# A change to a kernel

A Trainium2 kernel in raw Bass for eight cores. Each change is traced through the code before it is run; then its result is given, and at the end why.

## The kernel

This version passes the check below. Parts that the changes do not touch are left out, as marked.

~~~python
from contextlib import ExitStack
import concourse.bass as bass
from concourse import mybir
F32 = mybir.dt.float32
F32R = mybir.dt.float32r
I32 = mybir.dt.int32
U32 = mybir.dt.uint32
ALU = mybir.AluOpType
ACT = mybir.ActivationFunctionType
AX = mybir.AxisListType.X
B, NUM_NUM, NUM_CAT, VOCAB = 2048, 13, 26, 1250
E, L, H = 64, 3, 2
F = NUM_NUM + NUM_CAT
D = E // H
SCALE = float(D) ** -0.5
P = 128
CORES = 8
PER_CORE = B // CORES
J = 3
T = 2
G = 2
TOK = J * F
QROWS = T * F
GROUP = T * J
GROUPS = -(-PER_CORE // GROUP)
CHUNKS = -(-GROUPS // G)
PAIRS = CHUNKS // 2
COLS = CHUNKS * G * T
MAIN = 17
SAMPLES = G * J
MAIN_ROWS = MAIN * SAMPLES
REST_ROWS = (NUM_CAT - MAIN) * SAMPLES
REST_ODD = P // 2
REST_ALL = REST_ODD + REST_ROWS
CAT_COLS = MAIN_ROWS + REST_ROWS
NUM_ROWS = NUM_NUM * SAMPLES
MAIN_IDX, REST_IDX = CHUNKS * T, PAIRS * T
PARTS = -(-GROUPS * J // P)
ROWS = -(-GROUPS * J // PARTS)
AHEAD, PAST = 3, 4
STEPS = range(-AHEAD, CHUNKS + PAST)
def groups_in(c):
    return min(G, GROUPS - c * G)
def recsys_attention(nc, num, cat, tables, w_key, w_val, wres_t, w_fin, b_fin, out):
    with ExitStack() as ctx:
        def sb(name, shape, dt=F32):
            return ctx.enter_context(nc.sbuf_tensor(name, shape, dt))
        def bank(name):
            return ctx.enter_context(nc.psum_tensor(name, [P, 512], F32))
        def sem(name):
            return ctx.enter_context(nc.semaphore(name))
        def each_layer(name, layers=L):
            return [sem(f"{name}{n}") for n in range(layers)]
# ... lines 54 to 67 left out
        res_parts = [sb(f"res_{part}", [P, L - 1, T, E], F32R) for part in ("hi", "lo")]
        out_parts = [sb(f"out_{part}", [P, H, T, F], F32R) for part in ("hi", "lo")]
        fin_b = sb("fin_b", [ROWS, 1])
        ident = sb("ident", [P, P])
        same = sb("same", [P, J])
        halves = sb("halves", [P, T])
        idx = MAIN_IDX + REST_IDX
        cat_sb = sb("cat_sb", [P, idx + 2], I32)
        cat_all = sb("cat_all", [P, idx + 2])
        cat_f, main_base, rest_base = cat_all[:, 0:idx], cat_all[:, idx:idx + 1], cat_all[:, idx + 1:]
        neg_f = sb("neg_f", [P, idx])
        row_main = sb("row_main", [P, CHUNKS, T], U32)
        row_rest = sb("row_rest", [P, PAIRS, T], U32)
        num_in = sb("num_in", [NUM_ROWS, CHUNKS * T + 2 * E])
        num_sb, num_w, num_b = num_in[:, 0:CHUNKS * T], num_in[:, CHUNKS * T:CHUNKS * T + E], num_in[:, CHUNKS * T + E:]
        tok_main = sb("tok_main", [MAIN_ROWS, CHUNKS, T, E])
        tok_rest = sb("tok_rest", [REST_ALL, PAIRS, T, E])
        tok_num = sb("tok_num", [NUM_ROWS, 2, T, E])
        tok_mul = sb("tok_mul", [NUM_ROWS, T, E])
        x_hi = [sb(f"x_hi{n}", [P, G, TOK], F32R) for n in range(L)]
        x_lo = [sb(f"x_lo{n}", [P, G, TOK], F32R) for n in range(L)]
        x_diag = [sb(f"x_diag{n}", [P, G, J, T, F]) for n in range(L)]
        x_end = sb("x_end", [P, G, J, F])
        keys = [sb(f"keys{n}", [P, G, J, H, F]) for n in range(L)]
        vals = [sb(f"vals{n}", [TOK, G, T, H, E]) for n in range(L - 1)]
        probs = [sb(f"probs{n}", [QROWS, G, H, J, F]) for n in range(L)]
        top = [sb(f"top{n}", [QROWS, G, J, H]) for n in range(L)]
        den = [sb(f"den{n}", [QROWS, G, H, J]) for n in range(L)]
        inv = [sb(f"inv{n}", [QROWS, G, H, J]) for n in range(L)]
        mix = [sb(f"mix{n}", [TOK, G * H, J, T, F]) for n in range(L - 1)]
        worth = sb("worth", [QROWS, H, G, J, F])
        gain = sb("gain", [QROWS, H, G, J, F])
        skip = sb("skip", [P, G, J, F])
        num_h = sb("num_h", [QROWS, H, G, J])
        part_h = sb("part_h", [QROWS, H, G, J])
        partial = sb("partial", [QROWS, CHUNKS * G, J])
        partial_skip = sb("partial_skip", [P, CHUNKS * G, J])
        z, size, ez, y = [sb(name, [ROWS, PARTS * T]) for name in ("z", "size", "ez", "y")]
        ps_key, ps_s, ps_t = bank("ps_key"), bank("ps_s"), bank("ps_t")
        ps_val, ps_worth = bank("ps_val"), bank("ps_worth")
        ps_y = [bank(f"ps_y{n}") for n in range(L - 1)]
        ps_x = bank("ps_x")
        kq_loaded = sem("kq_loaded")
        vo_loaded = sem("vo_loaded")
        res_loaded = sem("res_loaded")
        num_loaded = sem("num_loaded")
        fin_loaded = sem("fin_loaded")
        cat_loaded = sem("cat_loaded")
        res_zeroed = sem("res_zeroed")
        blank = sem("blank")
        masks_made = sem("masks_made")
        key_prod = sem("key_prod")
        val_prod = sem("val_prod")
        out_prod = sem("out_prod")
# ... lines 122 to 126 left out
        parts_made = sem("parts_made")
        idx_step = sem("idx_step")
        mul_done = sem("mul_done")
        num_ready = sem("num_ready")
        main_in = [sem(f"main_in{k}") for k in range(4)]
        rest_in = [sem(f"rest_in{k}") for k in range(2)]
        x_turned = sem("x_turned")
# ... lines 134 to 158 left out
        y_step = sem("y_step")
        written = sem("written")
        tab_rows = tables.rearrange("c v e -> (c v) e")
        mix_t = ps_t[0:TOK, :].rearrange("p (n q) -> p n q", q=P)
        last_l = L - 1
        KEYS_MADE, VALS_MADE, RES_MADE, OUT_MADE = 1, 2, 3, 4
        def chunks_at(i):
            return [i - lag if 0 <= i - lag < CHUNKS else None for lag in range(-AHEAD, PAST + 1)]
        def even(ng):
            return ng * TOK + ng * TOK % 2
        with nc.Block() as block:
            @block.sync
            def _(sp):
                sp.dma_start(cat_sb[:], cat).then_inc(cat_loaded, 16)
                sp.dma_start(val_in[:], w_val).then_inc(vo_loaded, 16)
                sp.dma_start(fin_in[:], w_fin).then_inc(fin_loaded, 16)
                sp.wait_ge(res_zeroed, 1)
                for t in range(T):
                    sp.dma_start(res_w[E * t:E * (t + 1), :, t, :], wres_t.rearrange("l i o -> i l o")).then_inc(res_loaded, 16)
                sp.wait_ge(y_step, 6)
                sp.dma_start(out, y[:]).then_inc(written, 16)
                sp.wait_ge(written, 16)
            @block.gpsimd
            def _(pool):
                def gather_main(c, t):
                    if c >= 4:
                        pool.wait_ge(x_turned, c - 3)
                    pool.indirect_dma_start(
                        out=tok_main[:, c, t, :], out_offset=None, in_=tab_rows,
                        in_offset=bass.IndirectOffsetOnAxis(ap=row_main[0:MAIN_ROWS, c, t:t + 1], axis=0),
                    ).then_inc(main_in[c % 4], 16)
                def gather_rest(m, t):
                    if m >= 2:
                        pool.wait_ge(x_turned, 2 * m - 3)
                    pool.indirect_dma_start(
                        out=tok_rest[:, m, t, :], out_offset=None, in_=tab_rows,
                        in_offset=bass.IndirectOffsetOnAxis(ap=row_rest[0:REST_ALL, m, t:t + 1], axis=0),
                    ).then_inc(rest_in[m % 2], 16)
                def gather_next(i, k):
                    m, odd = (i + 3) // 2, (i + 3) % 2
                    if 1 <= m < PAIRS:
                        if odd == 0:
                            if k < 2:
                                gather_main(2 * m, k)
                            else:
                                gather_rest(m, 0)
                        elif k == 0:
                            gather_rest(m, 1)
                        else:
                            gather_main(2 * m + 1, k - 1)
                def multiply_numbers(c):
                    if c:
                        pool.wait_ge(num_ready, c)
                    nc.gpsimd.tensor_tensor(
                        tok_mul[:], num_w.unsqueeze(1).to_broadcast([NUM_ROWS, T, E]),
                        num_sb[:, c * T:(c + 1) * T].unsqueeze(2).to_broadcast([NUM_ROWS, T, E]),
                        ALU.mult).then_inc(mul_done, 1)
                def add_bias(c):
                    pool.wait_ge(mul_done, c + 1)
                    if c >= 2:
                        pool.wait_ge(x_turned, c - 1)
                    nc.gpsimd.tensor_tensor(tok_num[:, c % 2], tok_mul[:],
                                            num_b.unsqueeze(1).to_broadcast([NUM_ROWS, T, E]), ALU.add).then_inc(num_ready, 1)
                def multiply_skip(c):
                    pool.wait_ge(diag_ready[last_l], c + 1)
                    if c:
                        pool.wait_ge(skip_summed, c)
                    ng = groups_in(c)
                    nc.gpsimd.tensor_tensor(skip[:, 0:ng].rearrange("p g j f -> p (g j) f"),
                                            x_end[:, 0:ng].rearrange("p g j f -> p (g j) f"),
                                            skip_w[:].unsqueeze(1).to_broadcast([P, ng * J, F]), ALU.mult).then_inc(skip_ready, 1)
                def multiply_worth(c):
                    pool.wait_ge(val_ready[last_l], c + 1)
                    pool.wait_ge(exp_ready[last_l], c + 1)
                    if c:
                        pool.wait_ge(num_done, c)
                    ng = groups_in(c)
                    nc.gpsimd.tensor_tensor(gain[:, :, 0:ng].rearrange("p h g j k -> p h g (j k)"),
                                            probs[last_l][:, 0:ng].rearrange("p g h j k -> p h g (j k)"),
                                            worth[:, :, 0:ng].rearrange("p h g j k -> p h g (j k)"), ALU.mult).then_inc(gain_ready, 1)
                nc.gpsimd.memset(res_w[:], 0.0).then_inc(res_zeroed, 1)
                nc.gpsimd.memset(ident[:], 0.0)
                nc.gpsimd.memset(same[:], 1.0).then_inc(blank, 1)
                pool.wait_ge(blank, 1)
                nc.gpsimd.affine_select(out=ident[:], in_=ident[:], compare_op=ALU.not_equal, fill=1.0, base=0,
                                        pattern=[[-1, P]], channel_multiplier=1)
                nc.gpsimd.affine_select(out=same[:], in_=same[:], compare_op=ALU.is_ge, fill=0.0, base=0,
                                        pattern=[[-F, J]], channel_multiplier=1).then_inc(blank, 1)
                pool.wait_ge(blank, 2)
                nc.gpsimd.affine_select(out=same[:], in_=same[:], compare_op=ALU.is_ge, fill=0.0, base=F - 1,
                                        pattern=[[F, J]], channel_multiplier=-1)
                for x in x_diag:
                    last = nc.gpsimd.memset(x[:], 0.0)
                last.then_inc(masks_made, 1)
                pool.wait_ge(idx_step, 5)
                for t in range(T):
                    gather_main(0, t)
                pool.wait_ge(idx_step, 6)
                for t in range(T):
                    gather_rest(0, t)
                pool.wait_ge(num_loaded, 16)
                multiply_numbers(0)
                add_bias(0)
                for t in range(T):
                    gather_main(1, t)
                for i in STEPS:
# ... lines 265 to 272 left out
                    if this is not None:
                        pool.wait_ge(sub_ready[0], this + 1)
                    gather_next(i, 2)
                    if past2 is not None:
                        multiply_worth(past2)
                for k in range(4):
                    pool.wait_ge(main_in[k], 16 * T * len(range(k, CHUNKS, 4)))
                for k in range(2):
                    pool.wait_ge(rest_in[k], 16 * T * len(range(k, PAIRS, 2)))
            @block.tensor
            def _(pe):
                def turn(c):
                    m, rest = c // 2, slice(c % 2 * REST_ODD, c % 2 * REST_ODD + REST_ROWS)
                    pe.wait_ge(main_in[c % 4], 16 * T * (c // 4 + 1))
                    pe.wait_ge(rest_in[m % 2], 16 * T * (m // 2 + 1))
                    pe.wait_ge(num_ready, c + 1)
                    if c:
                        pe.wait_ge(diag_ready[0], c)
                    nc.tensor.transpose(ps_x[:, 0:MAIN_ROWS], tok_main[:, c].rearrange("p t e -> p (t e)"),
                                        ident[0:MAIN_ROWS, 0:MAIN_ROWS])
                    nc.tensor.transpose(ps_x[:, MAIN_ROWS:CAT_COLS], tok_rest[rest, m].rearrange("p t e -> p (t e)"),
                                        ident[rest, rest])
                    nc.tensor.transpose(ps_x[:, CAT_COLS:CAT_COLS + NUM_ROWS], tok_num[:, c % 2].rearrange("p t e -> p (t e)"),
                                        ident[0:NUM_ROWS, 0:NUM_ROWS]).then_inc(x_turned, 1)
                def by_parts(out, w_parts, x_parts, stop=True):
                    for k, (w, x) in enumerate(((0, 0), (0, 1), (1, 0))):
                        last = nc.tensor.matmul(out, w_parts[w], x_parts[x], start=(k == 0), stop=(stop and k == 2), skip_group_check=True)
                    return last
                def flat(parts, *at):
                    names = "abcd"[:len(parts[0].shape) - 1 - len(at)]
                    return [x[(slice(None), *at)].rearrange(f"p {' '.join(names)} -> p ({' '.join(names)})") for x in parts]
                def x_parts(n, ng):
                    return [x[:].rearrange("p g x -> p (g x)")[:, 0:even(ng)] for x in (x_hi[n], x_lo[n])]
                def project_keys(n, c):
                    ng = groups_in(c)
                    high, low = x_parts(n, ng)
                    pe.wait_ge(hi_ready[n], c + 1)
# ... lines 310 to 318 left out
                def project_values(n, c):
                    for g in range(groups_in(c)):
                        last = by_parts(ps_val[0:TOK, g * T * H * E:(g + 1) * T * H * E], (x_hi[n][:, g, :], x_lo[n][:, g, :]),
                                        flat(val_parts, n))
                    last.then_inc(val_done[n], 1)
                def project_worth(c):
                    ng = groups_in(c)
                    for h in range(H):
                        last = by_parts(ps_worth[0:QROWS, h * G * TOK:h * G * TOK + even(ng)], flat(out_parts, h), x_parts(last_l, ng))
                    last.then_inc(val_done[last_l], 1)
                def turn_probs(n, c):
                    for g in range(groups_in(c)):
                        for h in range(H):
                            k = (g * H + h) * P
                            last = nc.tensor.transpose(ps_t[0:TOK, k:k + QROWS], probs[n][:, g, h, :, :].rearrange("p j k -> p (j k)"),
                                                       ident[0:QROWS, 0:QROWS])
                    last.then_inc(t_done[n], 1)
                def score(n, c):
                    for g in range(groups_in(c)):
                        for j in range(J):
                            k = (g * J + j) * H * F
                            last = nc.tensor.matmul(ps_s[0:QROWS, k:k + H * F], x_diag[n][:, g, j, :, :].rearrange("p t q -> p (t q)"),
                                                    keys[n][:, g, j, :, :].rearrange("p h k -> p (h k)"),
                                                    start=True, stop=True, skip_group_check=True)
                    last.then_inc(s_done[n], 1)
                def skip_into(n, c):
                    ng = groups_in(c)
                    by_parts(ps_y[n][:, 0:even(ng)], flat(res_parts, n), x_parts(n, ng), stop=False)
                def mix_values(n, c):
                    for g in range(groups_in(c)):
                        for h in range(H):
                            for t in range(T):
                                last = nc.tensor.matmul(ps_y[n][E * t:E * (t + 1), g * TOK:(g + 1) * TOK], vals[n][:, g, t, h, :],
                                                        mix[n][:, g * H + h, :, t, :],
                                                        start=False, stop=(h == H - 1), skip_group_check=True)
                    last.then_inc(y_done[n], 1)
                def wait(s, count):
                    if count > 0:
                        pe.wait_ge(s, count)
# ... lines 358 to 365 left out
                for h, ps in enumerate((ps_val, ps_worth)):
# ... lines 367 to 370 left out
                    nc.tensor.matmul(ps[0:E, (L - 1) * E:L * E], wo_sb[rows, L - 1, :], wv_sb[rows, L - 1, 0, :],
                                     start=True, stop=True, skip_group_check=True).then_inc(val_prod, 1)
                pe.wait_ge(masks_made, 1)
                turn(0)
# ... lines 375 to 379 left out
                nc.tensor.matmul(ps_s[:, H * F:(H + 1) * F], wres_sb, fin_w,
                                 start=True, stop=True, skip_group_check=True).then_inc(out_prod, 1)
                keys_taken = values_taken = turned_taken = (None, 0)
                scores_taken = (out_kept, 1)
                for i in STEPS:
# ... lines 385 to 451 left out
                    if this is not None:
                        pe.wait_ge(val_ready[0], this + 1)
                        pe.wait_ge(mix_ready[0], this + 1)
                        mix_values(0, this)
                pe.wait_ge(fin_done, CHUNKS)
                pe.wait_ge(diag_ready[0], CHUNKS)
                for part in range(PARTS):
                    rows = slice(part * ROWS, (part + 1) * ROWS)
                    for x, ones in ((partial, same[0:QROWS, 0:T]), (partial_skip, halves[:])):
                        last = nc.tensor.matmul(ps_x[0:ROWS, part * T:(part + 1) * T], x[:].rearrange("p s j -> p (s j)")[:, rows], ones,
                                                start=(x is partial), stop=(x is partial_skip), skip_group_check=True)
                last.then_inc(z_done, 1)
            @block.scalar
            def _(act):
                def copy(to, of):
                    return nc.scalar.activation(to, of, ACT.Copy)
                def tokens(ng, rows):
                    return ps_x[rows, 0:G * TOK].rearrange("p (f g j) -> p g j f", g=G, j=J)[:, 0:ng]
                def sums(n, ng, rows):
                    return ps_y[n - 1][rows, 0:ng * TOK].rearrange("p (g j f) -> p g j f", g=ng, j=J)
                def take_high(n, ng, x):
                    copy(x_hi[n][:, 0:ng].rearrange("p g (j f) -> p g j f", j=J), x).then_inc(hi_ready[n], 1)
                def take_halves(n, ng, xs):
                    for t, x in enumerate(xs):
                        last = copy(x_diag[n][E * t:E * (t + 1), 0:ng, :, t, :], x)
                    last.then_inc(diag_ready[n], 1)
                half_rows = [slice(E * t, E * (t + 1)) for t in range(T)]
                def take_x_high(c):
                    ng = groups_in(c)
                    act.wait_ge(x_turned, c + 1)
                    take_high(0, ng, tokens(ng, slice(0, P)))
                def take_x_halves(c):
                    ng = groups_in(c)
                    act.wait_ge(lo_ready[0], c + 1)
                    take_halves(0, ng, [tokens(ng, rows) for rows in half_rows])
                def take_y_high(n, c):
                    ng = groups_in(c)
                    act.wait_ge(y_done[n], c + 1)
                    take_high(n + 1, ng, sums(n + 1, ng, slice(0, P)))
                def take_y_halves(n, c):
                    ng = groups_in(c)
                    act.wait_ge(lo_ready[n + 1], c + 1)
                    if n + 1 == last_l:
                        if c:
                            act.wait_ge(skip_ready, c)
                        copy(x_end[:, 0:ng], sums(n + 1, ng, slice(0, P)))
                    take_halves(n + 1, ng, [sums(n + 1, ng, rows) for rows in half_rows])
                def take_keys(n, c):
                    ng = groups_in(c)
                    act.wait_ge(key_done[n], c + 1)
                    copy(keys[n][:, 0:ng].rearrange("p g j h k -> p h (g j) k"),
                         ps_key[:, 0:H * G * TOK].rearrange("p (h n k) -> p h n k", h=H, k=F)[:, :, 0:ng * J]).then_inc(key_ready[n], 1)
                def take_values(n, c):
                    ng = groups_in(c)
                    act.wait_ge(val_done[n], c + 1)
                    copy(vals[n][:, 0:ng].rearrange("p g t h e -> p (g t h e)"), ps_val[0:TOK, 0:ng * T * H * E]).then_inc(val_ready[n], 1)
                def take_worth(c):
                    ng = groups_in(c)
                    act.wait_ge(val_done[last_l], c + 1)
                    if c:
                        act.wait_ge(gain_ready, c)
                    copy(worth[:, :, 0:ng].rearrange("p h g j k -> p h (g j k)"),
                         ps_worth[0:QROWS, 0:H * G * TOK].rearrange("p (h x) -> p h x", h=H)[:, :, 0:ng * TOK]).then_inc(val_ready[last_l], 1)
                def spread(n, c, js=range(J)):
                    k = groups_in(c) * H
                    act.wait_ge(t_done[n], c + 1)
                    for j in js:
                        last = nc.scalar.activation(mix[n][:, 0:k, j, :, :].rearrange("p n t q -> p n (t q)"), mix_t[:, 0:k, 0:QROWS],
                                                    ACT.Copy, scale=same[0:TOK, j:j + 1])
                    if j == J - 1:
                        last.then_inc(mix_ready[n], 1)
                def exponentials(n, c):
                    ng = groups_in(c)
                    act.wait_ge(sub_ready[n], c + 1)
                    nc.scalar.activation(probs[n][:, 0:ng], probs[n][:, 0:ng], ACT.Exp, scale=SCALE).then_inc(exp_ready[n], 1)
                act.dma_start(key_in[:], w_key).then_inc(kq_loaded, 16)
                act.dma_start(num_in[:], num).then_inc(num_loaded, 16)
                act.dma_start(fin_b[:], b_fin).then_inc(fin_loaded, 16)
                act.wait_ge(key_kept, H)
# ... lines 531 to 581 left out
            def _(dve):
                def sums(n, c):
                    ng = groups_in(c)
                    dve.wait_ge(exp_ready[n], c + 1)
                    nc.vector.tensor_reduce(den[n][:, 0:ng], probs[n][:, 0:ng], AX, ALU.add).then_inc(den_ready[n], 1)
                def invert(n, c):
                    ng = groups_in(c)
                    dve.wait_ge(den_ready[n], c + 1)
                    nc.vector.reciprocal(inv[n][:, 0:ng], den[n][:, 0:ng]).then_inc(inv_ready[n], 1)
                def probabilities(n, c):
                    k = groups_in(c) * H * J
                    dve.wait_ge(inv_ready[n], c + 1)
                    whole = probs[n][:].rearrange("p g h j k -> p (g h j) k")[:, 0:k]
                    nc.vector.tensor_tensor(whole, whole,
                                            inv[n][:].rearrange("p g h j -> p (g h j)")[:, 0:k].unsqueeze(2).to_broadcast([QROWS, k, F]),
                                            ALU.mult).then_inc(p_ready[n], 1)
                def maxima(n, c):
                    dve.wait_ge(s_done[n], c + 1)
                    for g in range(groups_in(c)):
                        nc.vector.tensor_reduce(top[n][:, g].rearrange("p j h -> p (j h)"),
                                                ps_s[0:QROWS, g * J * H * F:(g + 1) * J * H * F].rearrange("p (r k) -> p r k", k=F),
                                                AX, ALU.max).then_inc(top_ready[n], 1)
                def subtract(n, c):
                    for g in range(groups_in(c)):
                        dve.wait_ge(top_ready[n], c * G + (g + 1))
                        last = nc.vector.tensor_tensor(
                            probs[n][:, g].rearrange("p h j k -> p j h k"),
                            ps_s[0:QROWS, g * J * H * F:(g + 1) * J * H * F].rearrange("p (j h k) -> p j h k", j=J, h=H),
                            top[n][:, g].unsqueeze(3).to_broadcast([QROWS, J, H, F]), ALU.subtract)
                    last.then_inc(sub_ready[n], 1)
                def low_part(n, c):
                    ng = groups_in(c)
                    dve.wait_ge(hi_ready[n], c + 1)
                    if n:
                        whole = ps_y[n - 1][:, 0:ng * TOK].rearrange("p (g j f) -> p g j f", g=ng, j=J)
                    else:
                        whole = ps_x[:, 0:G * TOK].rearrange("p (f g j) -> p g j f", g=G, j=J)[:, 0:ng]
                    nc.vector.tensor_tensor(x_lo[n][:, 0:ng].rearrange("p g (j f) -> p g j f", j=J), whole,
                                            x_hi[n][:, 0:ng].rearrange("p g (j f) -> p g j f", j=J), ALU.subtract).then_inc(lo_ready[n], 1)
                def skip_logits(c):
                    ng = groups_in(c)
                    dve.wait_ge(skip_ready, c + 1)
                    nc.vector.tensor_reduce(partial_skip[:, c * G:c * G + ng, :].rearrange("p g j -> p (g j)"),
                                            skip[:, 0:ng].rearrange("p g j f -> p (g j) f"), AX, ALU.add).then_inc(skip_summed, 1)
                def head_logits(c):
                    ng = groups_in(c)
                    dve.wait_ge(gain_ready, c + 1)
                    nc.vector.tensor_reduce(num_h[:, :, 0:ng], gain[:, :, 0:ng], AX, ALU.add).then_inc(num_done, 1)
                def head_means(c):
                    ng = groups_in(c)
                    dve.wait_ge(inv_ready[last_l], c + 1)
                    dve.wait_ge(num_done, c + 1)
                    nc.vector.tensor_tensor(part_h[:, :, 0:ng], num_h[:, :, 0:ng], inv[last_l][:, 0:ng].rearrange("p g h j -> p h g j"),
                                            ALU.mult).then_inc(part_done, 1)
                def add_heads(c):
                    ng = groups_in(c)
                    dve.wait_ge(part_done, c + 1)
                    nc.vector.tensor_tensor(partial[:, c * G:c * G + ng, :], part_h[:, 0, 0:ng], part_h[:, 1, 0:ng],
                                            ALU.add).then_inc(fin_done, 1)
                for x in (key_w, val_w, out_w, halves):
                    nc.vector.memset(x[:], 0.0)
                dve.wait_ge(cat_loaded, 16)
                nc.vector.tensor_copy(cat_all[:], cat_sb[:]).then_inc(idx_step, 1)
                dve.wait_ge(idx_step, 1)
                nc.vector.tensor_scalar(neg_f[:], cat_f, 0.0, float(VOCAB), ALU.is_lt, ALU.mult).then_inc(idx_step, 1)
                dve.wait_ge(idx_step, 2)
                nc.vector.tensor_tensor(neg_f[:], cat_f, neg_f[:], ALU.add).then_inc(idx_step, 1)
                dve.wait_ge(idx_step, 3)
                nc.vector.tensor_scalar(cat_f, neg_f[:], 0.0, float(VOCAB - 1), ALU.max, ALU.min).then_inc(idx_step, 1)
                dve.wait_ge(idx_step, 4)
                nc.vector.tensor_scalar(row_main[:].rearrange("p c t -> p (c t)"), cat_f[:, 0:MAIN_IDX], main_base, None,
                                        ALU.add).then_inc(idx_step, 1)
                nc.vector.tensor_scalar(row_rest[:].rearrange("p m t -> p (m t)"), cat_f[:, MAIN_IDX:], rest_base, None,
                                        ALU.add).then_inc(idx_step, 1)
                for x in (partial, partial_skip):
                    nc.vector.memset(x[:, GROUPS:, :], 0.0)
                for t in range(T):
                    nc.vector.memset(halves[E * t:E * (t + 1), t:t + 1], 1.0)
                for h, ps in enumerate((ps_key, ps_t)):
                    dve.wait_ge(key_prod, h + 1)
                    for t in range(T):
                        half = slice(E * t, E * (t + 1))
                        last = nc.vector.tensor_copy(key_w[half, :, h, t, :], ps[half, 0:L * E].rearrange("p (n x) -> p n x", n=L))
                    last.then_inc(key_kept, 1)
                for h, ps in enumerate((ps_val, ps_worth)):
                    dve.wait_ge(val_prod, h + 1)
                    for t in range(T):
                        half = slice(E * t, E * (t + 1))
                        last = nc.vector.tensor_copy(val_w[half, :, t, h, :], ps[half, 0:(L - 1) * E].rearrange("p (n x) -> p n x", n=L - 1))
                    last.then_inc(val_kept, 1)
                for h, ps in enumerate((ps_val, ps_worth)):
                    last = nc.vector.tensor_copy(mixed_w[:, h, :, :], ps[0:E, (L - 1) * E:L * E].unsqueeze(1).to_broadcast([E, T, E]))
                last.then_inc(mixed_kept, 1)
                def low_weights(k, whole, parts):
                    dve.wait_ge(hi_made, k)
                    nc.vector.tensor_tensor(parts[1][:], whole[:], parts[0][:], ALU.subtract).then_inc(parts_made, 1)
                low_weights(KEYS_MADE, key_w, key_parts)
                low_part(0, 0)
                low_weights(VALS_MADE, val_w, val_parts)
                dve.wait_ge(out_prod, 1)
                for t in range(T):
                    half = slice(E * t, E * (t + 1))
# ... lines 684 to 687 left out
                for i in STEPS:
# ... lines 689 to 722 left out
                    if ahead1:
                        low_part(0, ahead1)
                dve.wait_ge(fin_loaded, 16 * 2)
                dve.wait_ge(z_done, 1)
                nc.vector.tensor_scalar(z[:], ps_x[0:ROWS, 0:PARTS * T], fin_b[:, 0:1], None, ALU.add).then_inc(y_step, 1)
                dve.wait_ge(y_step, 1)
                nc.vector.scalar_tensor_tensor(out=size[:], in0=z[:], scalar=-1.0, in1=z[:], op0=ALU.mult, op1=ALU.max).then_inc(y_step, 1)
                dve.wait_ge(e_done, 1)
                nc.vector.tensor_scalar(y[:], ez[:], 1.0, None, ALU.add).then_inc(y_step, 1)
                nc.vector.scalar_tensor_tensor(out=z[:], in0=z[:], scalar=0.0, in1=ez[:], op0=ALU.is_ge,
                                               op1=ALU.max).then_inc(y_step, 1)
                dve.wait_ge(y_step, 3)
                nc.vector.reciprocal(size[:], y[:]).then_inc(y_step, 1)
                dve.wait_ge(y_step, 5)
                nc.vector.tensor_tensor(y[:], z[:], size[:], ALU.mult).then_inc(y_step, 1)
def kernel(**inputs):
    import numpy as np
    import concourse.bacc as bacc
    from concourse.bass_utils import run_bass_kernel_spmd as run
    a = {k.removeprefix("L0_rec_"): np.asarray(v) for k, v in inputs.items()}
    order = np.minimum(np.arange(COLS * J), PER_CORE - 1)
    def by_category(x):
        rows = x[order].reshape(CHUNKS, G, T, J, NUM_CAT).transpose(4, 1, 3, 0, 2).reshape(CAT_COLS, CHUNKS, T)
        main, rest = np.zeros((P, CHUNKS, T), np.int32), np.zeros((P, PAIRS, T), np.int32)
        main[:MAIN_ROWS] = rows[:MAIN_ROWS]
        rest[:REST_ROWS] = rows[MAIN_ROWS:, 0::2]
        rest[REST_ODD:REST_ALL] = rows[MAIN_ROWS:, 1::2]
        return np.concatenate([main.reshape(P, -1), rest.reshape(P, -1)], axis=1)
    def by_number(x):
        return np.ascontiguousarray(x[order].reshape(CHUNKS, G, T, J, NUM_NUM).transpose(4, 1, 3, 0, 2).reshape(NUM_ROWS, CHUNKS * T))
    fin = a["W_final"].reshape(F, E)
    shared = {
        "tables": a["cat_tables"],
        "w_key": np.stack([a["W_K"]] * T + [a["W_Q"]]).transpose(2, 1, 0, 3),
        "w_val": np.stack([a["W_V"]] * T + [a["W_O"].transpose(0, 2, 1)]).transpose(2, 1, 0, 3),
        "wres_t": a["W_Res"][:L - 1].transpose(0, 2, 1),
        "w_fin": np.concatenate([fin[NUM_NUM:].T, fin[:NUM_NUM].T] + [a["W_Res"][L - 1]] * T, axis=1),
        "b_fin": np.repeat(a["b_final"][None], ROWS, axis=0),
    }
    shared = {k: np.ascontiguousarray(v) for k, v in shared.items()}
    first_row = np.repeat(np.arange(NUM_CAT, dtype=np.int32) * VOCAB, SAMPLES)
    base = np.zeros((P, 2), np.int32)
    base[:MAIN_ROWS, 0] = first_row[:MAIN_ROWS]
    base[:REST_ROWS, 1] = base[REST_ODD:REST_ALL, 1] = first_row[MAIN_ROWS:]
    num_weights = np.concatenate([np.repeat(a[name], SAMPLES, axis=0) for name in ("W_num", "b_num")], axis=1)
    cores = []
    for c in range(CORES):
        mine = slice(c * PER_CORE, (c + 1) * PER_CORE)
        cores.append({"num": np.concatenate([by_number(a["r_num_features"][mine]), num_weights], axis=1),
                      "cat": np.concatenate([by_category(a["r_cat_features"][mine]), base], axis=1)} | shared)
    nc = bacc.Bacc("TRN2", target_bir_lowering=False, num_devices=CORES)
    args = [nc.dram_tensor(f"in_{name}", x.shape, mybir.dt.from_np(x.dtype), kind="ExternalInput").ap() for name, x in cores[0].items()]
    args.append(nc.dram_tensor("out_y", (ROWS, PARTS * T), F32, kind="ExternalOutput").ap())
    recsys_attention(nc, *args)
    r = run(nc, [{f"in_{k}": v for k, v in x.items()} for x in cores], core_ids=list(range(CORES)))
    def in_order(y):
        rows = np.asarray(y).reshape(ROWS, PARTS, T).transpose(1, 0, 2).reshape(-1, T)[:GROUPS * J]
        return rows.reshape(GROUPS, J, T).transpose(0, 2, 1).reshape(-1)[:PER_CORE]
    return np.ascontiguousarray(np.concatenate([in_order(x["out_y"]) for x in r.results]))
~~~

## The check

Each version is built for the chip and then run in the instruction-level simulator with its race detector on. The run must end, and the outputs must be finite and agree with the reference within bounds. A version can fail by a data race, a semaphore race, a deadlock, NaN or inf, wrong values, a read of memory that it has not written, or a refusal by the build. The simulator fills memory that was never written with NaN and refuses most reads of bytes that still belong to an earlier tile.

## Change 1, to the kernel above

~~~diff
--- before.py
+++ after.py
@@ -24,17 +24,17 @@
 GROUP = T * J
 GROUPS = -(-PER_CORE // GROUP)
 CHUNKS = -(-GROUPS // G)
-PAIRS = CHUNKS // 2
-COLS = CHUNKS * G * T
+NT = G * T
+COLS = CHUNKS * NT
+CAT_ROWS = J * NUM_CAT
+NUM_ROWS = J * NUM_NUM
 MAIN = 17
-SAMPLES = G * J
-MAIN_ROWS = MAIN * SAMPLES
-REST_ROWS = (NUM_CAT - MAIN) * SAMPLES
+MAIN_GROUP = MAIN * J
+REST_GROUP = CAT_ROWS - MAIN_GROUP
+MAIN_ROWS, REST_ROWS = G * MAIN_GROUP, G * REST_GROUP
 REST_ODD = P // 2
 REST_ALL = REST_ODD + REST_ROWS
-CAT_COLS = MAIN_ROWS + REST_ROWS
-NUM_ROWS = NUM_NUM * SAMPLES
-MAIN_IDX, REST_IDX = CHUNKS * T, PAIRS * T
+PAIRS = CHUNKS // 2
 PARTS = -(-GROUPS * J // P)
 ROWS = -(-GROUPS * J // PARTS)
 AHEAD, PAST = 3, 4
@@ -71,19 +71,17 @@
         ident = sb("ident", [P, P])
         same = sb("same", [P, J])
         halves = sb("halves", [P, T])
-        idx = MAIN_IDX + REST_IDX
-        cat_sb = sb("cat_sb", [P, idx + 2], I32)
-        cat_all = sb("cat_all", [P, idx + 2])
-        cat_f, main_base, rest_base = cat_all[:, 0:idx], cat_all[:, idx:idx + 1], cat_all[:, idx + 1:]
-        neg_f = sb("neg_f", [P, idx])
+        main_sb, rest_sb = [sb(name, [P, COLS], I32) for name in ("main_sb", "rest_sb")]
+        main_f, rest_f, neg_f = [sb(name, [P, COLS]) for name in ("main_f", "rest_f", "neg_f")]
+        base_sb, base_f = sb("base_sb", [P, 2], I32), sb("base_f", [P, 2])
         row_main = sb("row_main", [P, CHUNKS, T], U32)
         row_rest = sb("row_rest", [P, PAIRS, T], U32)
-        num_in = sb("num_in", [NUM_ROWS, CHUNKS * T + 2 * E])
+        num_in = sb("num_in", [G * NUM_ROWS, CHUNKS * T + 2 * E])
         num_sb, num_w, num_b = num_in[:, 0:CHUNKS * T], num_in[:, CHUNKS * T:CHUNKS * T + E], num_in[:, CHUNKS * T + E:]
         tok_main = sb("tok_main", [MAIN_ROWS, CHUNKS, T, E])
         tok_rest = sb("tok_rest", [REST_ALL, PAIRS, T, E])
-        tok_num = sb("tok_num", [NUM_ROWS, 2, T, E])
-        tok_mul = sb("tok_mul", [NUM_ROWS, T, E])
+        tok_num = sb("tok_num", [G * NUM_ROWS, 2, T, E])
+        tok_mul = sb("tok_mul", [G * NUM_ROWS, T, E])
         x_hi = [sb(f"x_hi{n}", [P, G, TOK], F32R) for n in range(L)]
         x_lo = [sb(f"x_lo{n}", [P, G, TOK], F32R) for n in range(L)]
         x_diag = [sb(f"x_diag{n}", [P, G, J, T, F]) for n in range(L)]
@@ -112,7 +110,11 @@
         res_loaded = sem("res_loaded")
         num_loaded = sem("num_loaded")
         fin_loaded = sem("fin_loaded")
-        cat_loaded = sem("cat_loaded")
+        main_loaded = sem("main_loaded")
+        rest_loaded = sem("rest_loaded")
+        base_loaded = sem("base_loaded")
+        idx_blank = sem("idx_blank")
+        base_made = sem("base_made")
         res_zeroed = sem("res_zeroed")
         blank = sem("blank")
         masks_made = sem("masks_made")
@@ -162,6 +164,7 @@
         mix_t = ps_t[0:TOK, :].rearrange("p (n q) -> p n q", q=P)
         last_l = L - 1
         KEYS_MADE, VALS_MADE, RES_MADE, OUT_MADE = 1, 2, 3, 4
+        MAIN_IDX_MADE, REST_IDX_MADE = 5, 10
         def chunks_at(i):
             return [i - lag if 0 <= i - lag < CHUNKS else None for lag in range(-AHEAD, PAST + 1)]
         def even(ng):
@@ -169,7 +172,19 @@
         with nc.Block() as block:
             @block.sync
             def _(sp):
-                sp.dma_start(cat_sb[:], cat).then_inc(cat_loaded, 16)
+                for g in range(G):
+                    rows, skip = slice(g * MAIN_GROUP, (g + 1) * MAIN_GROUP), g * T
+                    sp.dma_start(main_sb[rows, 0:COLS - skip], cat[0:MAIN_GROUP, skip:COLS]).then_inc(main_loaded, 16)
+                sp.wait_ge(idx_blank, 2)
+                for g in range(G):
+                    rows = slice(g * MAIN_GROUP, (g + 1) * MAIN_GROUP)
+                    sp.dma_start(base_sb[rows, 0:1], cat[0:MAIN_GROUP, COLS:], allow_slow_non_contiguous=True).then_inc(base_loaded, 16)
+                for odd in range(2):
+                    for g in range(G):
+                        first, skip = odd * REST_ODD + g * REST_GROUP, (odd * G + g) * T
+                        rows = slice(first, first + REST_GROUP)
+                        sp.dma_start(rest_sb[rows, 0:COLS - skip], cat[MAIN_GROUP:, skip:COLS]).then_inc(rest_loaded, 16)
+                        sp.dma_start(base_sb[rows, 1:2], cat[MAIN_GROUP:, COLS:], allow_slow_non_contiguous=True).then_inc(base_loaded, 16)
                 sp.dma_start(val_in[:], w_val).then_inc(vo_loaded, 16)
                 sp.dma_start(fin_in[:], w_fin).then_inc(fin_loaded, 16)
                 sp.wait_ge(res_zeroed, 1)
@@ -189,7 +204,7 @@
                     ).then_inc(main_in[c % 4], 16)
                 def gather_rest(m, t):
                     if m >= 2:
-                        pool.wait_ge(x_turned, 2 * m - 3)
+                        pool.wait_ge(x_turned, 2 * m - 2)
                     pool.indirect_dma_start(
                         out=tok_rest[:, m, t, :], out_offset=None, in_=tab_rows,
                         in_offset=bass.IndirectOffsetOnAxis(ap=row_rest[0:REST_ALL, m, t:t + 1], axis=0),
@@ -210,15 +225,15 @@
                     if c:
                         pool.wait_ge(num_ready, c)
                     nc.gpsimd.tensor_tensor(
-                        tok_mul[:], num_w.unsqueeze(1).to_broadcast([NUM_ROWS, T, E]),
-                        num_sb[:, c * T:(c + 1) * T].unsqueeze(2).to_broadcast([NUM_ROWS, T, E]),
+                        tok_mul[:], num_w.unsqueeze(1).to_broadcast([G * NUM_ROWS, T, E]),
+                        num_sb[:, c * T:(c + 1) * T].unsqueeze(2).to_broadcast([G * NUM_ROWS, T, E]),
                         ALU.mult).then_inc(mul_done, 1)
                 def add_bias(c):
                     pool.wait_ge(mul_done, c + 1)
                     if c >= 2:
                         pool.wait_ge(x_turned, c - 1)
                     nc.gpsimd.tensor_tensor(tok_num[:, c % 2], tok_mul[:],
-                                            num_b.unsqueeze(1).to_broadcast([NUM_ROWS, T, E]), ALU.add).then_inc(num_ready, 1)
+                                            num_b.unsqueeze(1).to_broadcast([G * NUM_ROWS, T, E]), ALU.add).then_inc(num_ready, 1)
                 def multiply_skip(c):
                     pool.wait_ge(diag_ready[last_l], c + 1)
                     if c:
@@ -250,10 +265,10 @@
                 for x in x_diag:
                     last = nc.gpsimd.memset(x[:], 0.0)
                 last.then_inc(masks_made, 1)
-                pool.wait_ge(idx_step, 5)
+                pool.wait_ge(idx_step, MAIN_IDX_MADE)
                 for t in range(T):
                     gather_main(0, t)
-                pool.wait_ge(idx_step, 6)
+                pool.wait_ge(idx_step, REST_IDX_MADE)
                 for t in range(T):
                     gather_rest(0, t)
                 pool.wait_ge(num_loaded, 16)
@@ -283,17 +298,18 @@
             def _(pe):
                 def turn(c):
                     m, rest = c // 2, slice(c % 2 * REST_ODD, c % 2 * REST_ODD + REST_ROWS)
+                    x = ps_x[:, 0:G * TOK].rearrange("p (g x) -> p g x", g=G)
                     pe.wait_ge(main_in[c % 4], 16 * T * (c // 4 + 1))
                     pe.wait_ge(rest_in[m % 2], 16 * T * (m // 2 + 1))
                     pe.wait_ge(num_ready, c + 1)
                     if c:
                         pe.wait_ge(diag_ready[0], c)
-                    nc.tensor.transpose(ps_x[:, 0:MAIN_ROWS], tok_main[:, c].rearrange("p t e -> p (t e)"),
+                    nc.tensor.transpose(x[:, :, 0:MAIN_GROUP], tok_main[:, c].rearrange("p t e -> p (t e)"),
                                         ident[0:MAIN_ROWS, 0:MAIN_ROWS])
-                    nc.tensor.transpose(ps_x[:, MAIN_ROWS:CAT_COLS], tok_rest[rest, m].rearrange("p t e -> p (t e)"),
+                    nc.tensor.transpose(x[:, :, MAIN_GROUP:CAT_ROWS], tok_rest[rest, m].rearrange("p t e -> p (t e)"),
                                         ident[rest, rest])
-                    nc.tensor.transpose(ps_x[:, CAT_COLS:CAT_COLS + NUM_ROWS], tok_num[:, c % 2].rearrange("p t e -> p (t e)"),
-                                        ident[0:NUM_ROWS, 0:NUM_ROWS]).then_inc(x_turned, 1)
+                    nc.tensor.transpose(x[:, :, CAT_ROWS:TOK], tok_num[:, c % 2].rearrange("p t e -> p (t e)"),
+                                        ident[0:G * NUM_ROWS, 0:G * NUM_ROWS]).then_inc(x_turned, 1)
                 def by_parts(out, w_parts, x_parts, stop=True):
                     for k, (w, x) in enumerate(((0, 0), (0, 1), (1, 0))):
                         last = nc.tensor.matmul(out, w_parts[w], x_parts[x], start=(k == 0), stop=(stop and k == 2), skip_group_check=True)
@@ -466,7 +482,7 @@
                 def copy(to, of):
                     return nc.scalar.activation(to, of, ACT.Copy)
                 def tokens(ng, rows):
-                    return ps_x[rows, 0:G * TOK].rearrange("p (f g j) -> p g j f", g=G, j=J)[:, 0:ng]
+                    return ps_x[rows, 0:ng * TOK].rearrange("p (g f j) -> p g j f", g=ng, j=J)
                 def sums(n, ng, rows):
                     return ps_y[n - 1][rows, 0:ng * TOK].rearrange("p (g j f) -> p g j f", g=ng, j=J)
                 def take_high(n, ng, x):
@@ -615,7 +631,7 @@
                     if n:
                         whole = ps_y[n - 1][:, 0:ng * TOK].rearrange("p (g j f) -> p g j f", g=ng, j=J)
                     else:
-                        whole = ps_x[:, 0:G * TOK].rearrange("p (f g j) -> p g j f", g=G, j=J)[:, 0:ng]
+                        whole = ps_x[:, 0:ng * TOK].rearrange("p (g f j) -> p g j f", g=ng, j=J)
                     nc.vector.tensor_tensor(x_lo[n][:, 0:ng].rearrange("p g (j f) -> p g j f", j=J), whole,
                                             x_hi[n][:, 0:ng].rearrange("p g (j f) -> p g j f", j=J), ALU.subtract).then_inc(lo_ready[n], 1)
                 def skip_logits(c):
@@ -638,21 +654,29 @@
                     dve.wait_ge(part_done, c + 1)
                     nc.vector.tensor_tensor(partial[:, c * G:c * G + ng, :], part_h[:, 0, 0:ng], part_h[:, 1, 0:ng],
                                             ALU.add).then_inc(fin_done, 1)
+                nc.vector.memset(base_sb[:], 0).then_inc(idx_blank, 1)
+                nc.vector.memset(rest_sb[:], 0).then_inc(idx_blank, 1)
                 for x in (key_w, val_w, out_w, halves):
                     nc.vector.memset(x[:], 0.0)
-                dve.wait_ge(cat_loaded, 16)
-                nc.vector.tensor_copy(cat_all[:], cat_sb[:]).then_inc(idx_step, 1)
-                dve.wait_ge(idx_step, 1)
-                nc.vector.tensor_scalar(neg_f[:], cat_f, 0.0, float(VOCAB), ALU.is_lt, ALU.mult).then_inc(idx_step, 1)
-                dve.wait_ge(idx_step, 2)
-                nc.vector.tensor_tensor(neg_f[:], cat_f, neg_f[:], ALU.add).then_inc(idx_step, 1)
-                dve.wait_ge(idx_step, 3)
-                nc.vector.tensor_scalar(cat_f, neg_f[:], 0.0, float(VOCAB - 1), ALU.max, ALU.min).then_inc(idx_step, 1)
-                dve.wait_ge(idx_step, 4)
-                nc.vector.tensor_scalar(row_main[:].rearrange("p c t -> p (c t)"), cat_f[:, 0:MAIN_IDX], main_base, None,
-                                        ALU.add).then_inc(idx_step, 1)
-                nc.vector.tensor_scalar(row_rest[:].rearrange("p m t -> p (m t)"), cat_f[:, MAIN_IDX:], rest_base, None,
-                                        ALU.add).then_inc(idx_step, 1)
+                def make_rows(steps, raw, whole, base, rows, k):
+                    ps = slice(0, base.shape[0])
+                    idx, neg = [x[ps].rearrange("p (n x) -> p n x", x=k)[:, :, 0:T] for x in (whole, neg_f)]
+                    nc.vector.tensor_copy(idx, raw[ps].rearrange("p (n x) -> p n x", x=k)[:, :, 0:T]).then_inc(idx_step, 1)
+                    dve.wait_ge(idx_step, steps + 1)
+                    nc.vector.tensor_scalar(neg, idx, 0.0, float(VOCAB), ALU.is_lt, ALU.mult).then_inc(idx_step, 1)
+                    dve.wait_ge(idx_step, steps + 2)
+                    nc.vector.tensor_tensor(neg, idx, neg, ALU.add).then_inc(idx_step, 1)
+                    dve.wait_ge(idx_step, steps + 3)
+                    nc.vector.tensor_scalar(idx, neg, 0.0, float(VOCAB - 1), ALU.max, ALU.min).then_inc(idx_step, 1)
+                    dve.wait_ge(idx_step, steps + 4)
+                    nc.vector.tensor_scalar(rows[ps], idx, base, None, ALU.add).then_inc(idx_step, 1)
+                dve.wait_ge(base_loaded, 16 * 3 * G)
+                nc.vector.tensor_copy(base_f[:], base_sb[:]).then_inc(base_made, 1)
+                dve.wait_ge(main_loaded, 16 * G)
+                dve.wait_ge(base_made, 1)
+                make_rows(0, main_sb, main_f, base_f[0:MAIN_ROWS, 0:1], row_main, G * T)
+                dve.wait_ge(rest_loaded, 16 * 2 * G)
+                make_rows(MAIN_IDX_MADE, rest_sb, rest_f, base_f[0:REST_ALL, 1:2], row_rest, 2 * G * T)
                 for x in (partial, partial_skip):
                     nc.vector.memset(x[:, GROUPS:, :], 0.0)
                 for t in range(T):
@@ -742,14 +766,9 @@
     a = {k.removeprefix("L0_rec_"): np.asarray(v) for k, v in inputs.items()}
     order = np.minimum(np.arange(COLS * J), PER_CORE - 1)
     def by_category(x):
-        rows = x[order].reshape(CHUNKS, G, T, J, NUM_CAT).transpose(4, 1, 3, 0, 2).reshape(CAT_COLS, CHUNKS, T)
-        main, rest = np.zeros((P, CHUNKS, T), np.int32), np.zeros((P, PAIRS, T), np.int32)
-        main[:MAIN_ROWS] = rows[:MAIN_ROWS]
-        rest[:REST_ROWS] = rows[MAIN_ROWS:, 0::2]
-        rest[REST_ODD:REST_ALL] = rows[MAIN_ROWS:, 1::2]
-        return np.concatenate([main.reshape(P, -1), rest.reshape(P, -1)], axis=1)
+        return np.ascontiguousarray(x[order].reshape(COLS, J, NUM_CAT).transpose(2, 1, 0).reshape(CAT_ROWS, COLS))
     def by_number(x):
-        return np.ascontiguousarray(x[order].reshape(CHUNKS, G, T, J, NUM_NUM).transpose(4, 1, 3, 0, 2).reshape(NUM_ROWS, CHUNKS * T))
+        return np.ascontiguousarray(x[order].reshape(CHUNKS, G, T, J, NUM_NUM).transpose(1, 4, 3, 0, 2).reshape(G * NUM_ROWS, CHUNKS * T))
     fin = a["W_final"].reshape(F, E)
     shared = {
         "tables": a["cat_tables"],
@@ -760,11 +779,9 @@
         "b_fin": np.repeat(a["b_final"][None], ROWS, axis=0),
     }
     shared = {k: np.ascontiguousarray(v) for k, v in shared.items()}
-    first_row = np.repeat(np.arange(NUM_CAT, dtype=np.int32) * VOCAB, SAMPLES)
-    base = np.zeros((P, 2), np.int32)
-    base[:MAIN_ROWS, 0] = first_row[:MAIN_ROWS]
-    base[:REST_ROWS, 1] = base[REST_ODD:REST_ALL, 1] = first_row[MAIN_ROWS:]
-    num_weights = np.concatenate([np.repeat(a[name], SAMPLES, axis=0) for name in ("W_num", "b_num")], axis=1)
+    base = np.repeat(np.arange(NUM_CAT, dtype=np.int32) * VOCAB, J)[:, None]
+    num_weights = np.concatenate([np.repeat(a[name], J, axis=0) for name in ("W_num", "b_num")], axis=1)
+    num_weights = np.concatenate([num_weights] * G)
     cores = []
     for c in range(CORES):
         mine = slice(c * PER_CORE, (c + 1) * PER_CORE)
~~~

### Trace

1. The hunks in order.
 - Constants: NT=4, COLS=88, CAT_ROWS=78, NUM_ROWS now 39 (per group), MAIN_GROUP=51, REST_GROUP=27, MAIN_ROWS=102, REST_ROWS=54, REST_ODD=64, REST_ALL=118, CHUNKS=22, PAIRS=11.
 - Buffers: `cat_sb`/`cat_all` give way to `main_sb`, `rest_sb`, `main_f`, `rest_f`, `base_sb`, `base_f`; `neg_f` is 88 wide; the number buffers have G*NUM_ROWS=78 rows.
 - Semaphores: `cat_loaded` goes; `main_loaded`, `rest_loaded`, `base_loaded`, `idx_blank`, `base_made` come; new idx constants 5 and 10.
 - SP: ten DMAs replace one.
 - Pool: the `gather_rest` wait becomes 2m-2; number shapes and idx waits change.
 - PE: `turn` writes strided columns of `ps_x`.
 - ACT and DVE: reads of `ps_x` become `(g f j)`.
 - DVE: two memsets and `make_rows` twice.
 - Host: `by_category`, `by_number`, base and weights.

2. Is any unwritten byte of `main_sb` read? It has no memset. For g=0, rows 0:51 receive columns 0:88. For g=1, skip=2: rows 51:102 receive columns 0:86 from `cat[0:51, 2:88]`; columns 86 and 87 stay unwritten. `make_rows` reads `raw[ps]` with ps=0:102, viewed with x=4 and cut to `[:, :, 0:T]`, so columns 4n and 4n+1. At n=0 that is 0,1; at n=10 it is 40,41; at n=21 it is 84,85. The last read column lies below 86, and rows from 102 up are outside ps. The cut `0:T` excludes the hole.

3. The rest half. The (odd, g) blocks start at rows 0, 27, 64, 91 with skips 0, 2, 4, 6, so widths 88, 86, 84, 82. The view uses x=8: columns 8m, 8m+1, last 80 and 81, inside even the narrowest width. Rows 54:64 receive no DMA but lie in ps=0:118; `memset(rest_sb[:], 0)` fills them, and `base_sb` is zeroed too, so their index is 0, a legal table row.

4. Do the columns mean the right samples? Host column = 4c+2g+t, row = 3·cat+j. Main row 51g+3cat+j at column 4c+t holds host column 4c+2g+t. Rest block (odd, g) at column 8m+t holds 8m+4·odd+2g+t, which is chunk 2m+odd. Both match `row_main[:, c, t]` and `row_rest[:, m, t]`. Bases are `np.repeat(arange*VOCAB, J)`, rows 0:51 and 51:78, loaded beside the matching blocks.

5. Ordering of the memsets, the loads and the reads. `idx_blank` gets 1 from each memset and SP waits 2 before any DMA into `base_sb` or `rest_sb`; the main loads ahead of that wait touch only `main_sb`. DVE then waits 96 on `base_loaded`: two main-base plus four rest-base DMAs, six times 16. `main_loaded` 32 is two DMAs, `rest_loaded` 64 is four. Each wait is for the full total; the Trainium skill's DMA page says intermediate values prove nothing, but only the full count is used here. Deadlock? DVE issues the memsets before its first wait, and SP needs only those. The memset bytes under no DMA are ordered for the later DVE read through memset, `idx_blank`, SP, DMA, semaphore.

6. The `idx_step` counts. First call: increments 1 to 5, with waits 1 to 4 before each dependent operation. Second call with steps=5: the copy makes 6, waits 6, 7, 8, 9, final 10. Pool waits 5 and 10. Could the rest copy's increment stand in for the main row's fifth? Both are DVE instructions, and the Trainium skill calls VectorE's queue strict FIFO; the copy also follows `row_main` there. `neg_f` is rewritten after wait 6, which needs all six increments, so the earlier reader and writer have finished. `base_f` is copied under `base_made`, waited before the first scalar use; it serves the second call as well.

7. Operand legality. `tensor_scalar` takes [102,22,2] from `main_f` with a `[102,1]` fp32 scalar and writes [102,22,2] U32; the rest form is [118,11,2]. All start at partition 0, one quadrant. The single-column base DMAs carry `allow_slow_non_contiguous=True`; the builder's handling of that keyword is not printed. They make only 51 or 27 short runs each. Local `skip` in SP's function does not touch the buffer `skip` that Pool's closures use.

8. `turn`: `x` is [128, 2, 117] over columns 0:234 of one bank. The three outputs are [128,2,51], [128,2,27], [128,2,39], in total 102, 54 and 78 columns, equal to the input rows. Does a two-run fp32 output misplace elements? The PSUM page's pairing of slots concerns 1- and 2-byte transposes; these are F32. Matmul operands of unlike free shape occur in the printed `mix_values` (2-D output, 3-D moving); whether the transpose builder insists on matching 2-D shapes is not visible. Each start clears bits, not data, and nothing accumulates here. The rest input still starts at partition 0 or 64.

9. Readers of `ps_x`. Main row 51g+3cat+j lands at 117g+3cat+j; rest at 117g+51+3(cat-17)+j; number at 117g+78+3num+j. So the layout is (g f j). `tokens` and `low_part` read `0:ng*TOK` with `(g f j)`, g=ng. Chunk 21 has ng=1 and reads 0:117, group 0 only. Field order is unchanged.

10. Numbers. `transpose(1, 4, 3, 0, 2)` of (CHUNKS,G,T,J,NUM) gives G,NUM,J,CHUNKS,T: row 39g+3num+j. Weights repeat J times, then are stacked G times: 78 rows by 128. `num_in` is [78, 172]. Every printed use of NUM_ROWS as a buffer height now carries G.

11. Can the stricter `gather_rest` wait hang? `gather_rest(m,0)` comes at i=2m-3 through `gather_next(i, 2)`, after `pool.wait_ge(sub_ready[0], this + 1)`. For m=2, i=1: it needs x_turned 2, and sub_ready[0] at 2 means chunk 1 was scored, hence turned. m=6, i=9: x_turned 10, with chunk 9 already subtracted. m=10, i=17: x_turned 18, likewise. `gather_rest(m,1)` at i=2m-2 is later. Does it still guard the semaphore `rest_in[m % 2]`? It means turn(2m-3), the second user of pair m-2, has passed its wait, which is stronger than before.

12. Space and names. Old index buffers took 272+272+264=808 bytes; the new take 5·352+16=1776. Growth is under 1 KiB plus four semaphores. No printed line still uses `cat_f`, `cat_loaded`, `SAMPLES` or `CAT_COLS`. The host no longer copies categories into int32 arrays; with int32 input the concatenation with int32 base stays int32, with int64 input it would not. The input type is not printed.

13. Weighing: no race, hole, miscount or misplaced column survives the trace. Residual doubts are the input's integer type and the builder's view of 3-D transpose outputs. The riskiest new access is the read of un-memset `main_sb`, closed by `[:, :, 0:T]`, whose last column 85 was loaded. A pass is the forecast.

Verdict before the run: it passes the check (chance of passing: 86 in 100).

### Result

The version passed the check.

## Why change 1 passed

A near version failed with a data race:

~~~text
RaceCondition: Single-core race (core 0)
WRITE(base_sb) without proper synchronization with prior op WRITE(base_sb) which is DVE instruction #1, but this WRITE is only synchronized with DVE instructions through #0. The current op is SDMA packets on HWDGE queue of SP (qSPDynamicHW) engines 0,1,2 (#1 on engine 0).
Prior Instruction I-4402 : DVE Memset out=[dt.int32@base_sb_set:[[2, 128], [1, 2]]] mode=Const constant=0 
Current Instruction I-53 :  SP DMACopy out=[dt.int32@base_sb_set:[[2, 51], [1, 1]]] in=[dt.int32@in_cat_set+88:[[89, 51], [1, 1]]] queue=qSPDynamicHW mode=Copy oob_is_err=True cce_op=AluOpType.bypass single_packet=False ant_dge_precooked=True  update:S[base_loaded]+=16
~~~

From that version to this one (the hunks that bear on the fault; 2 others are left out):

~~~diff
--- before.py
+++ after.py
@@ -114,5 +114,5 @@
         rest_loaded = sem("rest_loaded")
         base_loaded = sem("base_loaded")
-        rest_blank = sem("rest_blank")
+        idx_blank = sem("idx_blank")
         base_made = sem("base_made")
         res_zeroed = sem("res_zeroed")
@@ -176,6 +176,8 @@
                     rows, skip = slice(g * MAIN_GROUP, (g + 1) * MAIN_GROUP), g * T
                     sp.dma_start(main_sb[rows, 0:COLS - skip], cat[0:MAIN_GROUP, skip:COLS]).then_inc(main_loaded, 16)
+                sp.wait_ge(idx_blank, 2)
+                for g in range(G):
+                    rows = slice(g * MAIN_GROUP, (g + 1) * MAIN_GROUP)
                     sp.dma_start(base_sb[rows, 0:1], cat[0:MAIN_GROUP, COLS:], allow_slow_non_contiguous=True).then_inc(base_loaded, 16)
-                sp.wait_ge(rest_blank, 1)
                 for odd in range(2):
                     for g in range(G):
@@ -655,6 +655,6 @@
                     nc.vector.tensor_tensor(partial[:, c * G:c * G + ng, :], part_h[:, 0, 0:ng], part_h[:, 1, 0:ng],
                                             ALU.add).then_inc(fin_done, 1)
-                nc.vector.memset(base_sb[:], 0)
-                nc.vector.memset(rest_sb[:], 0).then_inc(rest_blank, 1)
+                nc.vector.memset(base_sb[:], 0).then_inc(idx_blank, 1)
+                nc.vector.memset(rest_sb[:], 0).then_inc(idx_blank, 1)
                 for x in (key_w, val_w, out_w, halves):
                     nc.vector.memset(x[:], 0.0)
~~~

The easiest place to break was the zeroing of `base_sb` and `rest_sb` on DVE, followed by SP DMAs into the same bytes. Two engines write there, and only a semaphore orders them.

In this version each memset carries its own increment, `nc.vector.memset(base_sb[:], 0).then_inc(idx_blank, 1)` and the same on `rest_sb`. SP runs `sp.wait_ge(idx_blank, 2)` before the first DMA into either buffer. A count of 2 needs both memsets complete. The main index loads ahead of that wait touch only `main_sb`, which has no memset.

In the near version the `base_sb` memset had no increment. The `base_sb[rows, 0:1]` DMAs stood in the first loop, ahead of `sp.wait_ge(rest_blank, 1)`. The message names that pair: the DVE Memset I-4402, DVE instruction #1, against the SP DMACopy I-53 writing 51 rows of `base_sb`, with the DMA synchronized with DVE only through #0. On a chip the memset could land late and zero a base; that is not run.

The rule comes from the code and the message, and the Trainium skill's overview agrees that engines synchronize only through semaphores. The later DVE read is covered by `dve.wait_ge(base_loaded, 16 * 3 * G)`, 96 for six DMAs.

The trace in hindsight. Step 5 decided it: both memsets increment `idx_blank`, and SP waits for 2 before any DMA into those buffers. Recounted: 6·16=96, 2·16=32, 4·16=64.

Step 1 is false in "SP: ten DMAs replace one.": the new code issues twelve in place of the one, two into `main_sb`, six into `base_sb` and four into `rest_sb`. Step 5 counts them rightly as two, six and four.

The pass settles for the checker the doubts left in steps 7, 8 and 12: the keyword on the column DMAs, the two-run transpose outputs and the integer type of the input. Those three rested on builder behaviour or an unprinted type.

To carry over. To be checked when a change adds a memset under DMA loads from another queue, with no drain or barrier between them: that every memset of a loaded buffer is covered by a semaphore increment, its own or that of a later compute instruction on the same engine, and that the first DMA into that buffer on that queue stands after a wait for it.
